# A change to a kernel

A Trainium2 kernel in raw Bass. Each change is traced through the code before it is run; then its result is given, and at the end why.

## The inputs

From the reference program:

~~~python
kernel_name = 'mk_hybrid_d1_jaxref_r4_0cc6c8'
~~~

The reference program's inputs, by name, type and shape:

~~~text
L0_attn_a_hidden_states: float32 [4, 1024, 512]
L0_attn_a_Wq: float32 [512, 512]
L0_attn_a_Wk: float32 [512, 512]
L0_attn_a_Wv: float32 [512, 512]
L0_attn_a_Wo: float32 [512, 512]
L0_attn_a_gamma: float32 [32]
L0_attn_a_beta: float32 [32]
L0_attn_b_Wqkv_w: float32 [576, 512]
L0_attn_b_Wqkv_b: float32 [576]
L0_attn_b_out_w: float32 [512, 512]
L0_attn_b_out_b: float32 [512]
L0_ffn_W_gate: float32 [16, 512]
L0_ffn_W_qkv: float32 [1536, 512]
~~~

## The kernel

This version passes the check below. Parts that the changes do not touch are left out, as marked.

~~~python
from contextlib import ExitStack
import concourse.bass as bass
from concourse import mybir
F32 = mybir.dt.float32
BF16 = mybir.dt.bfloat16
ALU = mybir.AluOpType
ACT = mybir.ActivationFunctionType
AX_X = mybir.AxisListType.X
P = 128
B, T, C = 4, 1024, 512
HEADS, D = 16, 32
HG = P // D
NG = HEADS // HG
KC = C // P
NT = T // P
CHUNK = 512
NC = T // CHUNK
TPC = CHUNK // P
EPS = 1e-5
SCALE = float(D) ** -0.5
MASKED = -1.0e30
DMA = 16
SLOTS = 5
# ... lines 24 to 29 stand in the diff
    (0, "A", [(0, 0, 512, 0)]),
    (0, "A", [(1, 128, 384, 0), (3, 384, 128, 384)]),
    (0, "A", [(2, 256, 256, 0)]),
    (1, "B", [(0, 0, 512, 0)]),
    (1, "B", [(1, 0, 512, 0)]),
    (1, "B", [(2, 0, 512, 0)]),
    (1, "B", [(3, 0, 512, 0)]),
    (1, "C", [(4, 0, 512, 0)]),
    (1, "C", [(5, 128, 384, 0), (7, 384, 128, 384)]),
    (1, "C", [(6, 256, 256, 0)]),
]
NKB = len(KEY_BURSTS)
# ... lines 42 to 59 left out
HALVES = 2 * NKB
# ... lines 61 to 63 left out
SUMS_AT = (15, 9)
WEIGHT = {"keys": 1.3, "rows": 1.2, "av": 3.2, "sm": 1.1, "q": 3.5, "q2": 3.5, "k2": 3.5, "kvar": 0.9, "v2": 3.5,
          "ln": 0.9, "gt": 1.9, "gtt": 0.9, "kall": 3.5, "vall": 3.5, "kt": 0.9, "ks": 3.5, "vs": 1.9, "vst": 0.9,
          "mxt": 0.3, "rs": 0.9, "rw": 0.9}
PIECES = {"av": 4, "q": KC, "q2": KC, "k2": KC, "v2": 2, "ks": KC, "kall": KC, "vall": KC}
KEYS_TAKEN = {512: 1.25, 256: 0.85}
ROWS_TAKEN = {P * n: (masked, plain) for n, masked, plain in ((1, 0.95, 0.4), (2, 1.2, 0.65), (3, 1.45, 0.95), (4, 1.75, 1.25))}
UNITS = ("av", "sm", "q", "q2", "k2", "kvar", "v2", "ln", "gt", "gtt", "kall", "vall", "kt", "ks", "vs", "vst",
         "mxt", "rs", "rw", "out")
def parts_of(part):
    bursts = [n for n, burst in enumerate(KEY_BURSTS) if burst[1] == part]
    products = sorted((kb, q0, width, n, col) for n in bursts for kb, q0, width, col in KEY_BURSTS[n][2])
    return bursts, products
def norm_events(s, between):
    head = [("load", s, t) for t in range(TILES)], [("stats", s, t) for t in range(TILES)]
# ... lines 79 to 86 stand in the diff
    return [("k2", ph, 0), ("k2", ph, 1), ("ksq", ph, 0), ("q2", ph, 0), ("ksq", ph, 1), ("q2", ph, 1), ("kvar", ph, 0), ("kvar", ph, 1)]
def keys_and_values(kind, s):
    if kind == "squared":
        values = [("v2", s, pair, n) for pair in range(2) for n in range(NT // 2)]
        between = values[0:2] + values[4:6]
        return between, values[2:4] + values[6:8] + features(4 * s), features(4 * s + 1)
    queries = [[("q", 4 * s + g, c) for c in range(NC)] for g in range(2)]
    if kind == "gated":
        first = [("gt", s, 1), ("gtt", s, 0), queries[0][0], ("gtt", s, 1), ("gate", s), ("gate_exp", s), queries[0][1], ("gate_value", s)]
        first += [("kall", s, t) for t in range(NT)]
        first.insert(len(first) - 1, ("krep", s, 0))
# ... lines 98 to 101 left out
def pieces(event, kinds):
    if event[0] == "out" and kinds[event[1]] != "gated":
        return NG
    return PIECES.get(event[0], 1)
def in_pieces(events, kinds):
    return [e for event in events for e in [("more", event)] * (pieces(event, kinds) - 1) + [event]]
def weight(event, kinds):
    if event[0] == "more":
        return weight(event[1], kinds)
    if event[0] == "out":
        return (0.9 if kinds[event[1]] == "gated" else 3.5) / pieces(event, kinds)
# ... lines 113 to 123 stand in the diff
    at = [[] for _ in range(HALVES)]
    room = [KEYS_TAKEN[sum(p[2] for p in KEY_BURSTS[h // 2][2])] for h in range(HALVES)]
    more = ph + 1 < NG * len(kinds) and kinds[(ph + 1) // NG] != "squared"
    for k in range(NKB):
        at[2 * k].append(("keys", ph, k))
        if more and k < NRB:
            at[2 * k + 1].append(("rows", ph + 1, k))
            room[2 * k + 1] = taken(k)
    if kinds[s] != "squared":
        at[0].append(("split", ph, 1))
        at[3].append(("mxt", ph, 1))
# ... lines 135 to 148 left out
    for part in ("C", "A", "B"):
        of = ph - 1 if part == "C" else ph
# ... lines 151 to 155 left out
    for c in range(NC):
        of = ph - c
        if of < 0:
            continue
        at[SUMS_AT[c]].append(("sm", of, c))
        for event, later in sums_done(kinds[of // NG], of, c):
            at[SUMS_AT[c] + later].append(event)
    return at, room
def since(event):
    event = event[1] if event[0] == "more" else event
    if event[0] in ("q", "q2", "k2"):
        return (event[1] % NG + 1) * HALVES if event[1] % NG < 2 else 0
    if event[0] == "v2":
        return 2 * HALVES + 3 if event[2] else 3
    return 0
def mixed(one, other, kinds):
    load = [sum(weight(e, kinds) for e in part) or 1.0 for part in (one, other)]
    done, events, left = [0.0, 0.0], [], [list(one), list(other)]
    while left[0] or left[1]:
        x = 0 if not left[1] or left[0] and done[0] / load[0] <= done[1] / load[1] else 1
        done[x] += weight(left[x][0], kinds)
        events.append(left[x].pop(0))
    return events
# ... lines 179 to 185 stand in the diff
        for e, _, until in queue:
            ahead += weight(e, kinds)
            until = max(until, n + 1)
# ... lines 189 to 197 stand in the diff
    placed, ended, begun = [], set(), []
    def end(e):
        if e in begun:
            begun.remove(e)
        ended.add(e)
        placed.append(e)
    for e in events:
        if e[0] == "more" and e[1] in ended or e in ended:
            continue
        of = e[1] if e[0] == "more" else e
        if of[0] in UNITS and of not in begun:
# ... lines 209 to 216 left out
def banks_of(events):
    unit, of_bank, last, begun = {}, [0, 0], [-1, -2], {}
    for n, e in enumerate(events):
        of = e[1] if e[0] == "more" else e
        if of[0] not in UNITS:
            continue
        if of not in unit:
            bank = min((b for b in range(2) if b not in begun.values()), key=lambda b: last[b])
# ... lines 225 to 230 left out
def plan(kinds):
    stages = len(kinds)
    soft = kinds[0] != "squared"
    between, first, rest = keys_and_values(kinds[0], 0)
    head, steps = norm_events(0, [])
    events = head[0] + [("own_weights",)] + head[1] + [e for step in steps for e in step] + between + first
    if soft:
        rows = [("rows", 0, k) for k in range(NRB)]
        for n in range(max(len(rows), len(rest))):
            events += rows[n:n + 1] + rest[n:n + 1]
            if n == 3:
                events += [("mxr", 0, 0), ("split", 0, 0)]
            if n == 6:
                events.append(("mxt", 0, 0))
        events.append(("mxr", 0, 1))
    else:
        events += rest
    for s in range(stages):
        phases = [phase(kinds, NG * s + g) for g in range(NG)]
        halves = [h for at, _ in phases for h in at]
# ... lines 251 to 258 stand in the diff
            head, steps = norm_events(s + 1, [])
            behind = outs[half:]
            merged = []
            for t in range(NT // 2):
                of = next((n for n, e in enumerate(behind) if e[0] == "out"), len(behind) - 1) + 1
                merged += steps[t] + behind[:of]
                behind = behind[of:]
            merged += behind
            later = []
            for t in range(NT // 2):
                later += between[t:t + 1] + steps[NT // 2 + t]
# ... lines 270 to 292 stand in the diff
    events += [("av", last, "C"), ("sm", last, 1)] + [e for e, _ in sums_done(kinds[-1], last, 1)]
    events += parted(tail[early:])
    return two_banks(events)
class Count:
    def __init__(self):
        self.n = 0
    def next(self):
        self.n += 1
        return self.n
class Signals:
    def __init__(self, nc, ctx):
        self.all = []
        def sem(name):
            self.all.append(ctx.enter_context(nc.semaphore(name)))
            return self.all[-1]
        self.loaded = sem("loaded")
        self.built = sem("built")
        self.cleared = sem("cleared")
        self.vector_step = sem("vector_step")
        self.pool_step = sem("pool_step")
        self.tile_in = [sem(f"tile_in{n}") for n in range(TILES)]
        self.rest_in = [sem(f"rest_in{n}") for n in range(TILES)]
        self.stored = [sem(f"stored{n}") for n in range(TILES)]
        self.variance = sem("variance")
        self.normed = sem("normed")
        self.work_ready = [sem(f"work_ready{n}") for n in range(2)]
        self.work_free = [sem(f"work_free{n}") for n in range(2)]
        self.keys_scored = sem("keys_scored")
        self.probs_ready = sem("probs_ready")
        self.probs_masked = sem("probs_masked")
        self.probs_added = sem("probs_added")
        self.rows_scored = sem("rows_scored")
        self.maxima_ready = sem("maxima_ready")
        self.row_max = sem("row_max")
        self.max_split = sem("max_split")
        self.logits_ready = sem("logits_ready")
# ... lines 329 to 336 stand in the diff
        self.key_scales = sem("key_scales")
        self.biased = sem("biased")
        self.summed = sem("summed")
        numbers = [s.num for s in self.all]
        self.range = range(min(numbers), max(numbers) + 1)
        assert len(self.range) == len(self.all)
def make_constants(nc, ctx, sg):
    def sb(name, shape, dt=F32):
        return ctx.enter_context(nc.sbuf_tensor(name, shape, dt))
    k = {
        "ident": sb("ident", [P, P]),
# ... lines 348 to 358 left out
    with nc.Block() as block:
        @block.gpsimd
        def _(pool):
            pool.memset(k["ident"][:], 0.0).then_inc(sg.built, 1)
# ... lines 363 to 377 left out
            pool.affine_select(out=k["head_mean"][:], in_=k["head_mean"][:], compare_op=ALU.is_ge, fill=0.0, base=0,
                               pattern=[[-D, HG], [0, D]], channel_multiplier=1).then_inc(sg.built, 1)
            pool.wait_ge(sg.built, 7)
            pool.affine_select(out=k["head_mean"][:], in_=k["head_mean"][:], compare_op=ALU.is_ge, fill=0.0,
                               base=D - 1, pattern=[[D, HG], [0, D]], channel_multiplier=-1).then_inc(sg.built, 1)
# ... lines 383 to 390 left out
def prepare_squared(nc, sg, k, psum, w, dram):
    with ExitStack() as ctx:
        def sb(name, shape, dt=F32):
            return ctx.enter_context(nc.sbuf_tensor(name, shape, dt))
# ... lines 395 to 400 left out
        def _(sp):
            for i in range(HG):
                sp.dma_start(gamma[D * i:D * i + D, :], dram["gamma"].rearrange("(d a) -> d a", a=1)).then_inc(sg.loaded, DMA)
                sp.dma_start(beta[D * i:D * i + D, :], dram["beta"].rearrange("(d a) -> d a", a=1)).then_inc(sg.loaded, DMA)
            for n in ("wq", "wk"):
                sp.dma_start(raw[n][:], dram[n].rearrange("(g p) c -> p g c", p=P)).then_inc(sg.loaded, DMA)
        @block.vector
        def _(dve):
            dve.wait_ge(sg.loaded, everything)
# ... lines 410 to 419 left out
        def _(pe):
            pe.wait_ge(sg.loaded, everything)
# ... lines 422 to 433 left out
def act_buffers(nc, ctx, soft):
    tag = "soft" if soft else "squared"
    def sb(name, shape, dt=F32):
        return ctx.enter_context(nc.sbuf_tensor(f"{name}_{tag}", shape, dt))
# ... lines 438 to 440 left out
        "stats": sb("stats", [P, NT, 6]),
# ... lines 442 to 452 left out
    if soft:
        m["k"] = sb("k", [P, 2, T])
        m["v"] = sb("v", [P, 2, NT, D])
        m["maxima"] = sb("maxima", [P, 2, HG, NT, 2])
        m["minus_max"] = sb("minus_max", [P, NC, TPC, HG])
        m["rest_max"] = sb("rest_max", [P, TPC, HG])
        m["shift_cols"] = sb("shift_cols", [P, NC, TPC, HG, D], BF16)
        m["shift"] = sb("shift", [P, 2, NC, CHUNK], BF16)
        m["logit_parts"] = m["v_parts"] = sb("side_parts", [P, NC, CHUNK])
        for name in ("raw_logits", "logits", "g_exp", "is_max", "chosen", "gate"):
            m[name] = sb(name, [P, NT, HEADS])
        for name in ("logit_max", "exp_sum", "top", "best"):
            m[name] = sb(name, [P, NT])
        m["picking"] = sb("picking", [P, 2, C])
# ... lines 467 to 474 stand in the diff
        m["key_square"] = sb("key_square", [P, NC, CHUNK])
        m["query_square"] = sb("query_square", [P, NC, CHUNK])
        m["key_var"] = sb("key_var", [P, NC, TPC, HG])
        m["key_scale"] = sb("key_scale", [P, NG, NT, HG])
    return m
def act_program(nc, sg, k, psum, m, weights, stages, source, result, dram):
    kinds = [kind for kind, _ in stages]
    soft = kinds[0] != "squared"
    events = plan(kinds)
    unit = banks_of(events)
    bursts = [e for e in events if e[0] in ("keys", "rows")]
    burst_number = {e: n for n, e in enumerate(bursts)}
    of_kind = {}
# ... lines 488 to 494 stand in the diff
    def kind_of(s):
        return kinds[s]
    def w_of(s):
        return weights[kinds[s]]
    def bank(e):
        return unit[e][0]
    def wait_work(eng, e):
        eng.wait_ge(sg.work_ready[bank(e)], unit[e][1] + 1)
    def wait_free(eng, e):
        eng.wait_ge(sg.work_free[bank(e)], unit[e][1] + 1)
    def score_bank(e, i):
        return 2 + 2 * ((2 * burst_number[e] + i // 2) % 3) + i % 2
    def score_pair(e, a):
        first = score_bank(e, 2 * a)
# ... lines 509 to 512 left out
        before = NKB * ph + n - SLOTS
# ... lines 514 to 523 left out
    def tile_of(tensor, t):
        return tensor[:, P * t:P * t + P]
    def rows_of(dram, s, t):
        return dram[stages[s][1], P * t:P * t + P, :]
    def masks_until(ph, part, n=None):
# ... lines 529 to 536 left out
    def own_in(eng, known):
        if "weights" not in known:
            known.add("weights")
            eng.wait_ge(sg.loaded, DMA * own_weights)
    with nc.Block() as block:
        @block.sync
        def _(sp):
            stores = [Count() for _ in range(TILES)]
            for e in events:
                u = e[0]
                if u == "load":
                    _, s, t = e
                    if t >= TILES:
                        wait_work(sp, ("ln", s, t - TILES))
                    elif s:
                        wait_work(sp, ("ln", s - 1, NT - TILES + t))
                    if s >= B:
                        sp.wait_ge(sg.stored[t % TILES], DMA * (NT // TILES) * (s - B + 1))
                    sp.dma_start(m["tiles"][:, t % TILES, :], rows_of(source, s, t)).then_inc(sg.tile_in[t % TILES], DMA)
                elif u == "own_weights" and not soft:
                    sp.dma_start(weights["squared"]["wv"], load_rows(dram["squared"]["wvT"])).then_inc(sg.loaded, DMA)
                    sp.dma_start(weights["squared"]["wo"], load_rows(dram["squared"]["woT"])).then_inc(sg.loaded, DMA)
                elif u == "own_weights":
                    w, mqa, bias = weights["mqa"], dram["mqa"], dram["mqa"]["bqkv"]
                    sp.dma_start(w["wq"][:], load_rows(mqa["wqT"])).then_inc(sg.loaded, DMA)
                    sp.dma_start(w["wk"][:], load_rows(mqa["wk4T"])).then_inc(sg.loaded, DMA)
                    sp.dma_start(w["wv"][:], load_rows(mqa["wvT"])).then_inc(sg.loaded, DMA)
                    sp.dma_start(w["wo"], load_rows(mqa["woT"])).then_inc(sg.loaded, DMA)
                    for g in range(NG):
# ... lines 566 to 572 stand in the diff
                    for name, unit_of in (("wq", ("q2", last, NC - 1)), ("wk", ("k2", last, NC - 1)),
                                          ("wv", ("v2", len(stages) - 1, 1, NT // 2 - 1))):
                        wait_work(sp, unit_of)
                        at = ("wq", "wk", "wv").index(name)
                        sp.dma_start(weights["gated"][name], load_rows(dram["gated"]["wqkvT"][:, C * at:C * at + C])).then_inc(sg.loaded, DMA)
                    sp.dma_start(weights["gated"]["wg"][:, :, 0:HEADS], load_rows(dram["gated"]["wgateT"])).then_inc(sg.loaded, DMA)
                elif u == "rload":
                    _, s, t = e
                    if stores[t % TILES].n:
                        sp.wait_ge(sg.stored[t % TILES], DMA * stores[t % TILES].n)
                    sp.dma_start(m["rest"][:, t % TILES, :], rows_of(source, s, t)).then_inc(sg.rest_in[t % TILES], DMA)
                elif u == "out":
                    _, s, t = e
                    if kind_of(s) == "gated":
                        sp.wait_ge(sg.summed, earlier("out", e, "gated") + 1)
                    else:
                        wait_free(sp, e)
                    stores[t % TILES].next()
                    sp.dma_start(rows_of(result, s, t), m["rest"][:, t % TILES, :]).then_inc(sg.stored[t % TILES], DMA)
            for n in range(TILES):
                sp.wait_ge(sg.stored[n], DMA * stores[n].n)
            if not soft:
                sp.wait_ge(sg.loaded, DMA * (own_weights + NEXT_WEIGHTS))
        @block.gpsimd
        def _(pool):
            steps = Count()
            known = set()
            def then(ins):
                ins.then_inc(sg.pool_step, 1)
                pool.wait_ge(sg.pool_step, steps.next())
            if soft:
                for c in range(NC):
                    pool.memset(m["shift_cols"][:, c].rearrange("p t i d -> p (t i d)"), 0.0).then_inc(sg.cleared, 1)
                pool.wait_ge(sg.cleared, NC)
            for e in events:
                u = e[0]
                if u == "stats":
                    _, s, t = e
                    pool.wait_ge(sg.variance, place[e] + 1)
# ... lines 612 to 625 left out
                elif u == "add":
# ... lines 627 to 631 left out
                    if n in (1, 4):
                        if ph:
                            wait_work(pool, ("sm", ph - 1, c))
# ... lines 635 to 647 left out
                elif u == "split":
                    _, ph, c = e
                    pool.wait_ge(sg.row_max, place[e] + 1)
# ... lines 651 to 657 left out
                    then(pool.tensor_tensor(left, left, cols[:, :, :, 1], ALU.subtract))
                    pool.tensor_copy(cols[:, :, :, 2], left).then_inc(sg.max_split, 1)
                    pool.wait_ge(sg.max_split, place[e] + 1)
                elif u == "krep":
                    _, s, c = e
                    pool.wait_ge(sg.picked, place["kall", s, TPC * c + TPC - 1] + 1)
# ... lines 664 to 675 stand in the diff
                    if ph:
                        wait_work(pool, ("kvar", ph - 1, c))
                    keys = k_of(ph)[:, CHUNK * c:CHUNK * c + CHUNK]
                    pool.tensor_tensor(m["key_square"][:, c], keys, keys, ALU.mult).then_inc(sg.key_squares, 1)
                elif u == "qsq":
                    _, ph, c = e
                    wait_free(pool, ("q2", ph, c))
                    if ph:
                        wait_work(pool, ("sm", ph - 1, c))
                    queries = m["q"][:, ph % NG, CHUNK * c:CHUNK * c + CHUNK]
                    pool.tensor_tensor(m["query_square"][:, c], queries, queries, ALU.mult).then_inc(sg.query_squares, 1)
                elif u == "kvar":
# ... lines 688 to 691 left out
                    pool.tensor_tensor(m["key_scale"][:, ph % NG, TPC * c:TPC * c + TPC, :].rearrange("p t i -> p (t i)"),
                                       m["key_var"][:, c].rearrange("p t i -> p (t i)"), k["minus_half"][:], ALU.pow)\
                        .then_inc(sg.key_scales, 1)
                elif u == "out":
                    _, s, t = e
                    x = m["rest"][:, t % TILES, :]
                    loads = DMA * (2 * s + t // TILES + 1)
                    if kind_of(s) == "gated":
# ... lines 700 to 706 stand in the diff
                    x = m["rest"][:, t % TILES, :]
                    pool.wait_ge(sg.rest_in[t % TILES], DMA * (2 * s + t // TILES + 1))
                    pool.tensor_tensor(x, x, weights["mqa"]["bo"][:], ALU.add).then_inc(sg.biased, 1)
        @block.scalar
        def _(act):
            known = set()
            def take_out(e, out, source, bias=None):
                if bias is not None and soft:
                    own_in(act, known)
                wait_work(act, e)
                if bias is None:
                    ins = act.activation(out, source, ACT.Copy)
                else:
                    ins = act.activation(out, source, ACT.Identity, bias=bias)
                ins.then_inc(sg.work_free[bank(e)], 1)
            for e in events:
                u = e[0]
                if u == "keys":
# ... lines 725 to 728 left out
                    if not soft and n == 0:
                        act.wait_ge(sg.key_scales, NC * (ph + 1))
# ... lines 731 to 742 left out
                elif u == "ln":
                    _, s, t = e
                    if s and t == 0:
                        wait_work(act, ("q" if soft else "q2", 4 * s - 1, NC - 1))
                    take_out(e, m["xnT"][:, :, P * t:P * t + P], work[:, bank(e), :].rearrange("p (kc q) -> p kc q", kc=KC))
                elif u == "q":
                    _, ph, c = e
                    s, g = divmod(ph, NG)
                    take_out(e, m["q"][:, ph % NG, CHUNK * c:CHUNK * c + CHUNK], work[:, bank(e), :],
                             weights["mqa"]["bq"][:, g:g + 1] if kind_of(s) == "mqa" else None)
                elif u in ("q2", "k2"):
                    _, ph, c = e
                    take_out(e, m[u[0]][:, ph % NG, CHUNK * c:CHUNK * c + CHUNK], work[:, bank(e), :],
                             weights["squared"]["feature_bias"][:, 0:1])
                elif u in ("kt", "ks"):
                    _, s, c = e
                    take_out(e, m["k"][:, s % 2, CHUNK * c:CHUNK * c + CHUNK], work[:, bank(e), :],
                             weights["mqa"]["bk"][:, 0:1] if u == "ks" else None)
# ... lines 761 to 767 stand in the diff
                elif u == "mxt":
                    _, ph, c = e
                    take_out(e, m["shift"][:, ph % 2, c], work[:, bank(e), :].bitcast(BF16)[:, 0:CHUNK])
                elif u == "av" and e[2] != "C":
                    _, ph, part = e
                    c = "AB".index(part)
                    if ph >= Y_RING and part == "A":
                        wait_work(act, ("out", (ph - Y_RING) // NG, NT - 1))
                    take_out(e, y_of(ph)[:, CHUNK * c:CHUNK * c + CHUNK], work[:, bank(e), :])
                elif u == "sm":
                    _, ph, c = e
                    if ph:
                        if soft:
                            wait_work(act, ("rs", ph - 1, c))
                        else:
                            act.wait_ge(sg.normalized, place["nrm", ph - 1, c] + 1)
                    take_out(e, m["sums"][:, c], work[:, bank(e), :], None if soft else k["eps2"][:, 0:1])
        @block.vector
        def _(dve):
            steps = Count()
            known = set()
            def then(ins):
                ins.then_inc(sg.vector_step, 1)
                dve.wait_ge(sg.vector_step, steps.next())
            def each(x):
                return x[:, :, None].broadcast_to([P, NT, HEADS])
            def pick(e, weight_of, out):
# ... lines 795 to 798 left out
                some = m["picking"][:, n % 2, :].rearrange("p (d h) -> p d h", h=HEADS)
                dve.tensor_tensor(some, work[:, bank(e), :].rearrange("p (d h) -> p d h", h=HEADS),
                                  weight_of[:, t, None, :].broadcast_to([P, D, HEADS]), ALU.mult)\
                    .then_inc(sg.work_free[bank(e)], 1)
                wait_free(dve, e)
                dve.tensor_reduce(out, some, AX_X, ALU.add).then_inc(sg.picked, 1)
            for e in events:
# ... lines 806 to 822 left out
                elif u == "mxr":
                    _, ph, c = e
                    dve.wait_ge(sg.maxima_ready, 2 * (of_kind["rows", ph, 2 if c == 0 else NRB - 1] + 1))
                    if place[e] >= NC:
                        dve.wait_ge(sg.max_split, place[e] - NC + 1)
# ... lines 828 to 830 left out
                elif u == "stats":
                    _, s, t = e
                    dve.wait_ge(sg.tile_in[t % TILES], DMA * (2 * s + t // TILES + 1))
# ... lines 834 to 841 left out
                elif u == "gtt":
# ... lines 843 to 847 left out
                    ins.then_inc(sg.work_free[bank(e)], 1)
                elif u == "gate":
# ... lines 850 to 855 left out
                    dve.wait_ge(sg.logits_ready, place[e] + 1)
# ... lines 857 to 859 left out
                elif u == "gate_value":
                    dve.wait_ge(sg.gate_exp, sum(o[1] < e[1] for o in order["gate"]) + 1)
                    then(dve.reduce_sum(m["exp_sum"][:], m["g_exp"][:], AX_X))
                    then(dve.reciprocal(m["top"][:], m["exp_sum"][:]))
                    then(dve.tensor_tensor(m["gate"][:], m["chosen"][:], each(m["top"]), ALU.mult))
                elif u == "kall":
                    _, s, t = e
                    before = [o for o in unit if o[0] == "kt" and o[1] < s and o[2] == t // TPC]
# ... lines 868 to 870 left out
                elif u == "vall":
                    _, s, t = e
                    if s >= 2 and t == 0:
                        wait_work(dve, ("av", NG * (s - 2) + NG - 1, "C"))
                    pick(e, m["gate"], m["v"][:, s % 2, t, :])
                elif u == "vst":
                    _, s, c = e
# ... lines 878 to 890 stand in the diff
                    if 2 * s + pair >= V_RING:
                        wait_work(dve, ("av", 2 * (2 * s + pair - V_RING) + 1, "C"))
                    dve.tensor_copy(m["v"][:, (2 * s + pair) % V_RING, 2 * n:2 * n + 2, :], work[:, bank(e), :].rearrange("p (t c) -> p t c", t=2))\
                        .then_inc(sg.work_free[bank(e)], 1)
                elif u == "kvar":
                    _, ph, c = e
                    wait_work(dve, e)
                    if place[e] >= NC:
                        dve.wait_ge(sg.key_scales, place[e] - NC + 1)
                    dve.tensor_scalar(m["key_var"][:, c], work[:, bank(e), 0:HG * TPC].rearrange("p (t i) -> p t i", i=HG), EPS, float(D),
                                      ALU.add, ALU.mult).then_inc(sg.work_free[bank(e)], 1)
                elif u == "av" and e[2] == "C":
# ... lines 903 to 906 left out
                    dve.tensor_tensor(out, work[:, bank(e), :], out, ALU.add).then_inc(sg.work_free[bank(e)], 1)
                elif u == "nrm":
                    _, ph, c = e
                    part = "AC"[c]
                    wait_free(dve, ("sm", ph, c))
# ... lines 912 to 915 left out
                elif u == "rs":
                    _, ph, c = e
                    s, g = divmod(ph, NG)
                    wait_work(dve, e)
                    columns = work[:, bank(e), :].rearrange("p (t i d) -> p t i d", i=HG, d=D)[:, :, :, 0]
                    if kind_of(s) == "gated":
                        dve.reciprocal(m["inverse"][:, s % 2, TPC * c:TPC * c + TPC, HG * g:HG * g + HG], columns)\
                            .then_inc(sg.work_free[bank(e)], 1)
# ... lines 924 to 930 stand in the diff
                    out = y_of(ph)[:, CHUNK * c:CHUNK * c + CHUNK]
                    wait_work(dve, e)
                    wait_free(dve, ("av", ph, "AC"[c]))
                    dve.tensor_tensor(out, work[:, bank(e), :], out, ALU.mult).then_inc(sg.work_free[bank(e)], 1)
                elif u == "out":
                    _, s, t = e
                    wait_work(dve, e)
# ... lines 938 to 947 stand in the diff
                    else:
                        if kind_of(s) == "mqa":
                            dve.wait_ge(sg.biased, earlier("out", e, "mqa") + 1)
                        else:
                            dve.wait_ge(sg.rest_in[t % TILES], DMA * (2 * s + t // TILES + 1))
                        dve.tensor_tensor(x, work[:, bank(e), :], x, ALU.add).then_inc(sg.work_free[bank(e)], 1)
        @block.tensor
        def _(pe):
            known = set()
            begun = {}
# ... lines 958 to 963 left out
            def free(e):
                if unit[e][1] and e not in begun:
                    pe.wait_ge(sg.work_free[bank(e)], unit[e][1])
                return work[:, bank(e), :]
            def ready(e, ins):
                if not opening:
                    ins.then_inc(sg.work_ready[bank(e)], 1)
            def need(e):
                if e not in known:
                    known.add(e)
                    wait_free(pe, e)
# ... lines 975 to 995 left out
            for event in events:
# ... lines 997 to 1037 left out
                elif u == "sm":
                    _, ph, c = e
                    out = free(e)
                    if not soft:
                        pe.wait_ge(sg.query_squares, place["qsq", ph, c] + 1)
# ... lines 1043 to 1048 left out
                    if final:
                        pe.wait_ge(sg.probs_ready, 2 * (of_kind["keys", ph, NKB - 1] + 1))
                        pe.wait_ge(sg.probs_masked, masks_until(ph, "C"))
                        for x, (kb, q0, width, n, col) in enumerate(parts_of("C")[1]):
                            for i in range(HG):
                                ins = pe.matmul(out[D * i:D * i + D, q0:q0 + width], k["ones"][:], slot(ph, n)[:, i, col:col + width],
                                                start=False, stop=(x == len(parts_of("C")[1]) - 1 or not soft), skip_group_check=not soft)
                    ready(e, ins)
                elif u == "av":
                    _, ph, part = e
                    s, g = divmod(ph, NG)
                    numbers, products = parts_of(part)
                    out = free(e)
                    pe.wait_ge(sg.probs_ready, 2 * (of_kind["keys", ph, numbers[-1]] + 1))
                    if part != "B":
                        pe.wait_ge(sg.probs_masked, masks_until(ph, part))
                    if g == 0 and soft:
# ... lines 1066 to 1072 stand in the diff
                    for x, (kb, q0, width, n, col) in share(products, e, opening):
                        for i in range(HG):
                            if soft:
                                left = m["v"][:, s % 2, kb, :]
                            else:
                                left = m["v"][:, v_of(ph), kb, P * (g % 2) + D * i:P * (g % 2) + D * i + D]
# ... lines 1079 to 1128 left out
                elif u == "kvar":
                    _, ph, c = e
                    out = free(e)
                    pe.wait_ge(sg.key_squares, place["ksq", ph, c] + 1)
# ... lines 1133 to 1136 left out
                elif u == "kt":
                    _, s, c = e
                    out = free(e)
                    pe.wait_ge(sg.replicated, place["krep", s, c] + 1)
# ... lines 1141 to 1143 left out
                elif u == "mxt":
                    _, ph, c = e
                    out = free(e).bitcast(BF16)
                    pe.wait_ge(sg.max_split, place["split", ph, c] + 1)
                    for t in range(TPC):
                        ins = pe.transpose(tile_of(out, t), m["shift_cols"][:, c, t].rearrange("p i d -> p (i d)"), k["ident16"][:])
                    ready(e, ins)
                elif u == "rs":
                    _, ph, c = e
                    out = free(e)
                    need(("sm", ph, c))
                    for t in range(TPC):
                        ins = pe.transpose(tile_of(out, t), tile_of(m["sums"][:, c], t), k["ident"][:])
                    ready(e, ins)
# ... lines 1158 to 1166 stand in the diff
                    out = free(e)
                    for g in range(NG):
                        ph = NG * s + g
                        if kind_of(s) == "gated":
                            need(("av", ph, "AC"[t // TPC]))
                        elif kind_of(s) == "mqa":
                            need(("rw", ph, t // TPC))
                        else:
                            pe.wait_ge(sg.normalized, place["nrm", ph, t // TPC] + 1)
                    for g, _ in share(range(NG), e, opening):
                        y = tile_of(y_of(NG * s + g), t)
                        if kind_of(s) == "gated":
                            ins = pe.transpose(tile_of(out, g), y, k["ident"][:])
# ... lines 1180 to 1182 left out
    nc.all_engine_barrier(sems_to_clear=sg.range)
def build(nc, dram, out):
    with ExitStack() as ctx:
        sg = Signals(nc, ctx)
        psum = ctx.enter_context(nc.psum_tensor("banks", [P, 8, CHUNK], F32))
        k = make_constants(nc, ctx, sg)
# ... lines 1189 to 1198 stand in the diff
                    return own.enter_context(nc.sbuf_tensor(name, shape, F32))
                if stages is FIRST_ACT:
                    w = {"wq": wide[0][:], "wk": wide[1][:], "wv": wide[2][:], "wo": wide[3][:],
                         "feature_bias": plain("feature_bias", [P, 1])}
                    prepare_squared(nc, sg, k, psum, w, dram["squared"])
                    act_program(nc, sg, k, psum, act_buffers(nc, own, False), {"squared": w, "gated": gated}, stages, dram["x"], out, dram)
                else:
# ... lines 1206 to 1212 stand in the diff
    import concourse.bacc as bacc
    from concourse.bass_utils import run_bass_kernel_spmd
    def a(name):
        return np.asarray(inputs[f"L0_{name}"])
    def heads_inside(wt):
        return wt.reshape(C, HEADS, D).transpose(0, 2, 1).reshape(C, C)
    mqa, gated = a("attn_b_Wqkv_w").T, a("ffn_W_qkv").T
# ... lines 1220 to 1239 left out
~~~

## The check

Each version is built for the chip and then run in the instruction-level simulator with its race detector on. The run must end, and the outputs must be finite and agree with the reference within bounds. A version can fail by a data race, a semaphore race, a deadlock, NaN or inf, wrong values, a read of memory that it has not written, or a refusal by the build. The simulator fills memory that was never written with NaN and refuses most reads of bytes that still belong to an earlier tile.

## Change 1, to the kernel above

~~~diff
--- before.py
+++ after.py
@@ -24,6 +24,7 @@
 TILES = 4
 Y_RING = 6
 V_RING = 3
+SCALED = 4
 FIRST_ACT = [("squared", b) for b in range(B)]
 SECOND_ACT = [(kind, b) for kind in ("gated", "mqa", "gated") for b in range(B)]
 KEY_BURSTS = [
@@ -79,8 +80,8 @@
     steps = []
     for t in range(NT):
         steps.append([("ln", s, t)] + [("load", s, t + TILES)] * (t + TILES < NT))
-        if t >= 2 and t + 2 < NT:
-            steps[-1].append(("stats", s, t + 2))
+        if t and t + 3 < NT:
+            steps[-1].append(("stats", s, t + 3))
     between = [between[n::NT] for n in range(NT)] if len(between) > NT else [between[n:n + 1] for n in range(NT)]
     return head, [steps[t] + between[t] for t in range(NT)]
 def features(ph):
@@ -113,11 +114,16 @@
     return WEIGHT.get(event[0], 0.0) / pieces(event, kinds)
 def taken(n):
     return sum(ROWS_TAKEN[P * blocks][0 if p == t // TPC else 1] for t, p, blocks, col in ROW_BURSTS[n]) + 0.15
+def sprinkled(work, some):
+    placed, first = list(work), len(work) // 3
+    for n in reversed(range(len(some))):
+        placed.insert(first + (len(work) - first) * n // len(some), some[n])
+    return placed
 def sums_done(kind, ph, c):
     if kind == "gated":
         return [(("rs", ph, c), 2)]
     if kind == "mqa":
-        return [(("rs", ph, c), 2), (("widen", ph, c), 3), (("rw", ph, c), 4)]
+        return [(("rs", ph, c), 2), (("rw", ph, c), 4)]
     return [(("nrm", ph, c), 2)]
 def phase(kinds, ph):
     s = ph // NG
@@ -179,7 +185,14 @@
 def spread(kinds, halves, rooms, work):
     fixed = [sum(weight(e, kinds) for e in h if e[0] not in ("keys", "rows")) for h in halves]
     queue = [(e, since(e), until) for part, until in work for e in part]
-    events, carry = [], 0.0
+    events, carry, begun = [], 0.0, set()
+    def lay(n):
+        e = queue.pop(n)[0]
+        events.append(e)
+        if e[0] == "more":
+            begun.add(e[1])
+        begun.discard(e)
+        return weight(e, kinds)
     for n, h in enumerate(halves):
         events += h
         pace, ahead = 0.0, 0.0
@@ -189,9 +202,15 @@
             pace = max(pace, (ahead + sum(fixed[n:until])) / sum(rooms[n:until]))
         room = carry + pace * rooms[n] - fixed[n]
         least = 1.0 if any(e[0] == "av" or e[0] == "more" for e in h) else 0.5
+        sums_next = n + 1 < len(halves) and any(e[0] == "sm" for e in halves[n + 1])
+        if sums_next:
+            for of in list(begun):
+                while of in begun:
+                    room -= lay(next(x for x, (e, _, _) in enumerate(queue) if e == of or e[0] == "more" and e[1] == of))
         while queue and queue[0][1] <= n and (least * weight(queue[0][0], kinds) <= room or queue[0][2] <= n + 1):
-            room -= weight(queue[0][0], kinds)
-            events.append(queue.pop(0)[0])
+            if sums_next and queue[0][0][0] == "more" and queue[0][2] > n + 1:
+                break
+            room -= lay(0)
         carry = max(room, 0.0) if queue and queue[0][1] <= n else 0.0
     return events + [e for e, _, _ in queue]
 def two_banks(events):
@@ -251,8 +270,7 @@
         rooms = [x for _, room in phases for x in room]
         outs = [("out", s - 1, t) for t in range(NT)] if s else []
         if s:
-            outs = [("rload", s - 1, t) for t in range(TILES)] + [e for t in range(NT) for e in
-                                                                 [("out", s - 1, t)] + [("rload", s - 1, t + TILES)] * (t + TILES < NT)]
+            outs = [e for t in range(NT) for e in [("out", s - 1, t)] + [("rload", s - 1, t + TILES)] * (t + TILES < NT)]
         half = next((n for n, e in enumerate(outs) if e == ("out", s - 1, TPC)), 0)
         if s + 1 < stages:
             between, first, rest = keys_and_values(kinds[s + 1], s + 1)
@@ -270,23 +288,24 @@
             later += between[NT // 2:]
         else:
             head, merged, later, first, rest = ([], []), outs[half:], [], [], []
+        head = ([("rload", s - 1, t) for t in range(TILES)] * (s > 0) + head[0], head[1])
         def parted(part):
             return in_pieces(part, kinds)
         if kinds[s] == "squared":
             own = [features(4 * s + 2), features(4 * s + 3)]
-            work = [(head[0], 1), (mixed(parted(outs[:half]), parted(own[0]), kinds), 2 * HALVES - 2), (parted(own[1]), 3 * HALVES - 2)]
+            work = [(head[0], 1), (sprinkled(mixed(parted(outs[:half]), parted(own[0]), kinds), head[1]), 2 * HALVES - 2), (parted(own[1]), 3 * HALVES - 2)]
             if s == stages - 1:
                 work.append(([("next_weights",)], 3 * HALVES - 2))
         else:
             own = [[("q", 4 * s + g, c) for c in range(NC)] for g in (2, 3)]
-            work = [(head[0], 1), (parted(own[0]), HALVES - 2), (mixed(parted(outs[:half]), parted(own[1]), kinds), 2 * HALVES - 2)]
+            work = [(head[0], 1), (sprinkled(parted(own[0]), head[1]), HALVES - 2), (mixed(parted(outs[:half]), parted(own[1]), kinds), 2 * HALVES - 2)]
         if s == stages - 1:
             tail = [("rload", s, t) for t in range(TILES)]
             for t in range(NT):
                 tail += [("out", s, t)] + [("rload", s, t + TILES)] * (t + TILES < NT)
             early = tail.index(("out", s, TPC))
             halves[-2] += parted(tail[:early])
-        work += [(head[1], 2 * HALVES - 2), (parted(merged), 2 * HALVES + 6), (parted(later + first), (3 if kinds[s + 1:s + 2] != ["squared"] else NG) * HALVES - 2),
+        work += [(parted(merged), 2 * HALVES + 6), (parted(later + first), (3 if kinds[s + 1:s + 2] != ["squared"] else NG) * HALVES - 2),
                  (parted(rest), NG * HALVES)]
         events += spread(kinds, halves, rooms, work)
     last = NG * stages - 1
@@ -329,8 +348,6 @@
         self.gate_exp = sem("gate_exp")
         self.picked = sem("picked")
         self.replicated = sem("replicated")
-        self.biased_values = sem("biased_values")
-        self.widened = sem("widened")
         self.normalized = sem("normalized")
         self.key_squares = sem("key_squares")
         self.query_squares = sem("query_squares")
@@ -467,8 +484,7 @@
         m["k_token"] = sb("k_token", [P, NT, HG, D])
         m["inverse"] = sb("inverse", [P, 2, NT, HEADS])
         m["few_inverse"] = sb("few_inverse", [P, TPC, HG])
-        m["wide_inverse"] = sb("wide_inverse", [P, TPC, HG, D])
-        m["scaled_out"] = sb("scaled_out", [P, 2, C])
+        m["scaled_out"] = sb("scaled_out", [P, SCALED, C])
     else:
         m["k"] = sb("k", [P, NG, T])
         m["v"] = sb("v", [P, V_RING, NT, 2 * P])
@@ -488,7 +504,7 @@
     for e in bursts:
         of_kind[e] = sum(o[0] == e[0] for o in of_kind)
     order = {name: [e for e in events if e[0] == name] for name in
-             ("load", "rload", "stats", "out", "mxr", "split", "krep", "vst", "ksq", "qsq", "kvar", "nrm", "rs", "widen", "rw", "gate")}
+             ("load", "rload", "stats", "out", "mxr", "split", "krep", "vst", "ksq", "qsq", "kvar", "nrm", "rs", "rw", "gate")}
     order["picks"] = [e for e in events if e[0] in ("kall", "vall")]
     place = {e: n for name in order for n, e in enumerate(order[name])}
     work = psum[:, 0:2]
@@ -566,7 +582,7 @@
                         sp.dma_start(w["bq"][:, g:g + 1], bias[P * g:P * g + P].rearrange("(p a) -> p a", a=1)).then_inc(sg.loaded, DMA)
                     for i in range(HG):
                         sp.dma_start(w["bk"][D * i:D * i + D, :], bias[C:C + D].rearrange("(d a) -> d a", a=1)).then_inc(sg.loaded, DMA)
-                    sp.dma_start(w["bv"][:], bias[C + D:C + 2 * D].partition_broadcast(P)).then_inc(sg.loaded, DMA)
+                    sp.dma_start(w["bv"][0:D, :], bias[C + D:C + 2 * D].rearrange("(d a) -> d a", a=1)).then_inc(sg.loaded, DMA)
                     sp.dma_start(w["bo"][:], mqa["bout"].partition_broadcast(P)).then_inc(sg.loaded, DMA)
                 elif u == "next_weights":
                     last = NG * len(stages) - 1
@@ -664,12 +680,6 @@
                     some = slice(TPC * c, TPC * c + TPC)
                     pool.tensor_copy(m["k_token"][:, some, 1:HG, :],
                                      m["k_token"][:, some, 0:1, :].broadcast_to([P, TPC, HG - 1, D])).then_inc(sg.replicated, 1)
-                elif u == "widen":
-                    wait_free(pool, ("rs", *e[1:]))
-                    if place[e]:
-                        wait_work(pool, ("rw", *order["widen"][place[e] - 1][1:]))
-                    pool.tensor_copy(m["wide_inverse"][:], m["few_inverse"][:, :, :, None].broadcast_to([P, TPC, HG, D]))\
-                        .then_inc(sg.widened, 1)
                 elif u == "ksq":
                     _, ph, c = e
                     wait_free(pool, ("k2", ph, c))
@@ -700,7 +710,7 @@
                         n = earlier("out", e, "gated")
                         wait_free(pool, e)
                         pool.wait_ge(sg.rest_in[t % TILES], loads)
-                        pool.tensor_tensor(x, x, m["scaled_out"][:, n % 2, :], ALU.add).then_inc(sg.summed, 1)
+                        pool.tensor_tensor(x, x, m["scaled_out"][:, n % SCALED, :], ALU.add).then_inc(sg.summed, 1)
                 elif u == "rload" and kind_of(e[1]) == "mqa":
                     _, s, t = e
                     own_in(pool, known)
@@ -761,7 +771,7 @@
                 elif u == "gt":
                     take_out(e, m["logit_parts"][:, e[2]], work[:, bank(e), :])
                 elif u == "vs":
-                    take_out(e, m["v_parts"][:, e[2]], work[:, bank(e), :])
+                    take_out(e, m["v_parts"][:, e[2]], work[:, bank(e), :], weights["mqa"]["bv"][:, 0:1])
                 elif u == "gate_exp":
                     act.wait_ge(sg.logits_ready, sum(o[1] < e[1] for o in order["gate"]) + 1)
                     act.activation(m["g_exp"][:], m["logits"][:], ACT.Exp).then_inc(sg.gate_exp, 1)
@@ -878,13 +888,9 @@
                     if s >= 2 and c == 0:
                         wait_work(dve, ("av", NG * (s - 2) + NG - 1, "C"))
                     out = m["v"][:, s % 2, TPC * c:TPC * c + TPC, :]
-                    own_in(dve, known)
                     wait_work(dve, e)
                     ins = dve.tensor_reduce(out, work[:, bank(e), :].rearrange("p (t r d) -> p t d r", r=KC, d=D), AX_X, ALU.add)
                     ins.then_inc(sg.work_free[bank(e)], 1)
-                    wait_free(dve, e)
-                    dve.tensor_tensor(out, out, weights["mqa"]["bv"][:, None, :].broadcast_to([P, TPC, D]), ALU.add)\
-                        .then_inc(sg.biased_values, 1)
                 elif u == "v2":
                     _, s, pair, n = e
                     wait_work(dve, e)
@@ -924,7 +930,7 @@
                     else:
                         n = earlier("rs", e, "mqa")
                         if n:
-                            dve.wait_ge(sg.widened, n)
+                            wait_work(dve, order["rw"][n - 1])
                         dve.reciprocal(m["few_inverse"][:], columns).then_inc(sg.work_free[bank(e)], 1)
                 elif u == "rw":
                     _, ph, c = e
@@ -938,10 +944,10 @@
                     x = m["rest"][:, t % TILES, :]
                     if kind_of(s) == "gated":
                         n = earlier("out", e, "gated")
-                        if n >= 2:
-                            dve.wait_ge(sg.summed, n - 1)
+                        if n >= SCALED:
+                            dve.wait_ge(sg.summed, n - SCALED + 1)
                         wait_free(dve, ("rs", NG * s + NG - 1, t // TPC))
-                        dve.tensor_tensor(m["scaled_out"][:, n % 2, :].rearrange("p (h d) -> p h d", d=D),
+                        dve.tensor_tensor(m["scaled_out"][:, n % SCALED, :].rearrange("p (h d) -> p h d", d=D),
                                           work[:, bank(e), :].rearrange("p (h d) -> p h d", d=D),
                                           m["inverse"][:, s % 2, t, :, None].broadcast_to([P, HEADS, D]), ALU.mult)\
                             .then_inc(sg.work_free[bank(e)], 1)
@@ -1066,7 +1072,8 @@
                         if kind_of(s) == "gated":
                             pe.wait_ge(sg.picked, place["vall", s, NT - 1] + 1)
                         else:
-                            pe.wait_ge(sg.biased_values, place["vst", s, NC - 1] + 1)
+                            for half in range(NC):
+                                need(("vst", s, half))
                     if not soft:
                         for n in range(NT // 2):
                             need(("v2", s, g // 2, n))
@@ -1158,9 +1165,11 @@
                 elif u == "rw":
                     _, ph, c = e
                     out = free(e)
-                    pe.wait_ge(sg.widened, place["widen", ph, c] + 1)
+                    need(("rs", ph, c))
                     for t in range(TPC):
-                        ins = pe.transpose(tile_of(out, t), m["wide_inverse"][:, t].rearrange("p i d -> p (i d)"), k["ident"][:])
+                        for i in range(HG):
+                            ins = pe.matmul(tile_of(out[D * i:D * i + D, :], t), m["few_inverse"][:, t, i:i + 1].broadcast_to([P, D]), k["ident"][:],
+                                            start=True, stop=True)
                     ready(e, ins)
                 elif u == "out":
                     _, s, t = e
@@ -1189,10 +1198,12 @@
         wide = [ctx.enter_context(nc.sbuf_tensor(f"wide{n}", [P, KC, C], F32)) for n in range(4)]
         gated = {"wq": wide[0][:], "wk": wide[1][:], "wv": wide[2][:],
                  "wg": ctx.enter_context(nc.sbuf_tensor("g_wg", [P, KC, D], F32))}
+        bv = ctx.enter_context(nc.sbuf_tensor("bv", [P, 1], F32))
         with nc.Block() as block:
             @block.gpsimd
             def _(pool):
                 pool.memset(gated["wg"][:], 0.0)
+                pool.memset(bv[:], 0.0)
         for stages in (FIRST_ACT, SECOND_ACT):
             with ExitStack() as own:
                 def plain(name, shape):
@@ -1206,7 +1217,7 @@
                     w = {"gated": gated,
                          "mqa": {"wq": plain("m_wq", [P, KC, C]), "wk": plain("m_wk", [P, KC, P]), "wv": plain("m_wv", [P, KC, D]),
                                  "wo": wide[3][:], "bq": plain("bq", [P, NG]), "bk": plain("bk", [P, 1]),
-                                 "bv": plain("bv", [P, D]), "bo": plain("bo", [P, C])}}
+                                 "bv": bv[:], "bo": plain("bo", [P, C])}}
                     act_program(nc, sg, k, psum, act_buffers(nc, own, True), w, stages, out, out, dram)
 def kernel(**inputs):
     import numpy as np
~~~

### Trace

1. Inventory of the diff.
 - `SCALED = 4`, a ring depth for `scaled_out`.
 - `norm_events`: stats for tiles 4..7 move one step earlier.
 - `sprinkled` is new. `sums_done` loses `widen`.
 - `spread`: `lay`, `begun`, finishing of begun units before `sm`, and a `break`.
 - `plan`: the first four `rload` go into `head[0]`, and the head's stats are sprinkled into earlier work.
 - Semaphores `biased_values` and `widened` are removed. Buffer `wide_inverse` is removed, and `scaled_out` becomes [P,4,512].
 - `order` loses `widen`. The `bv` DMA becomes a [32,1] column. The pool's `widen` branch is removed.
 - The gated `out` uses `n % SCALED` on Pool and DVE. `vs` is evacuated with a bias. `vst` loses its add and its `own_in`.
 - `rs` waits on `rw`. `av` waits on `vst`. `rw` becomes 16 matmuls.
 - `bv` becomes a persistent [P,1] buffer with a memset.

2. Tiles and stats. Step 0 gives ln0, load4; step 1 gives ln1, load5, stats4; step 4 gives ln4, stats7; later steps have none. Does stats4 precede its load? load4 is in step 0, stats4 in step 1, and load7 (step 3) comes before stats7 (step 4). DVE also waits `sg.tile_in[t % TILES]` at `DMA * (2 * s + t // TILES + 1)`. At most four stats are ahead of their ln, as the head already had. Any smaller ring in the stats lines is left out of the listing.

3. `sprinkled`. With 12 work items and 4 stats, first = 4 and the insert points are 10, 8, 6, 4, taken in reverse, so stats0..3 stay in order. Their loads are in `head[0]`, due at 1, in front of them in the queue. The merged steps with ln come later in the queue. All `q` of the stage still precede ln(s+1,0), since `own[1]` precedes `merged`. With empty `some` nothing is inserted.

4. `spread`. Can `lay` lose or reorder a piece of one unit? `begun` gains `e[1]` on each `more` and drops the unit on its final event. The inner loop takes the first queue entry that is that unit or its `more`, so pieces keep their order and the final event ends the loop. The entries jumped over are entries of the other list of `mixed` or a sprinkled stats, which do not feed it. An `rload` or `ksq` that follows its unit in its own list still follows it. The `break` stops only a `more` whose `until` is above n+1, so deadlines hold, and `events + [e for e, _, _ in queue]` keeps leftovers. The set's iteration order can vary between two begun units, but either order is valid.

5. `rload`. At stage s, `rload(s-1, 0..3)` follows half 0. Are the stores of s-2 issued? They were merged in stage s-1, due by 2*HALVES+6 of that stage, so `stores[t % TILES].n` counts them and SP waits for them. The rows read are from `source`, and the same SP queue already waited at `load(s-1,t)` for the stores of stage s-1-B. For mqa, Pool's bias order stays 0,1,2,3, then 4.. after each out, which matches `earlier("out", e, "mqa") + 1`. The waits point only at earlier events. For s=0, `* (s > 0)` gives an empty list. `half` is now 8: four outs and four rloads, then out 4.

6. `scaled_out`. For n = 0..3 DVE has no wait. n = 4 writes slot 0 and waits `summed >= 1`, which is Pool's add for n=0. n = 5 waits 2, and n = 63 waits 60. Does Pool read the same slot? It uses `n % SCALED` after `wait_free(pool, e)`. The slot's reuse is covered.

7. `rs`/`rw`. `few_inverse` is a single buffer. DVE writes it on rs n after `wait_work(dve, order["rw"][n - 1])`, the PE's last matmul of rw n-1. Is rw n-1 earlier in the events? Sums at 15 and 9 give rs at 17 and 11 and rw at 19 and 13. At the tail, the last rs is gated and writes `inverse`, not `few_inverse`. So no cycle arises. PE waits `need(("rs", ph, c))`, whose `work_free` increment sits on the reciprocal. `order["rw"]` holds only mqa entries, so its index agrees with `earlier("rs", e, "mqa")`.

8. The new matmuls. lhsT is `few_inverse[:, t, i:i+1]` broadcast to [128,32], rhs is the identity [128,128], and out is partitions 32i..32i+31, columns 128t.. of one bank. The result at [m, n] is few_inverse[n,t,i], the value the former transpose gave. Does `start=True` on t=1 damage t=0? The Trainium skill's page "PSUM — Partial Sum Buffer" states that such a matmul clears bits, not data, over the bank and its quadrants, and nothing accumulates here. Output starts 0/32/64/96 suit the column tiles. Completion: "TensorE: Matmul & The Clock Gate" states that matmuls finish in program order, so the one increment on the last covers all 16. The zero step in this stationary operand, in its one free dimension, is an ordinary access-pattern step. The sums are positive, so no infinity multiplies the identity's zeros.

9. `bv`. The memset writes 0 to 128 partitions in the opening block, beside the `wg` memset, and the DMA later fills partitions 0..31. ACT reads `bv[:, 0:1]` after `own_in(act, known)`, reached because bias is not None and `soft`. Is the DMA count changed? It is one DMA replaced by one, so `own_weights` stands. `vst` sums r=4 groups of 32 columns after the transpose. Group 0 carries the bias and the others add 0, so v has it once. Partitions 32..127 hold zeros, not NaN.

10. Waits lost with blocks. DVE's `own_in` guarded only its read of the old `bv`, which is gone. PE replaces `biased_values` with `need(("vst", s, half))` for both halves, whose increment is now on the only write of `m["v"]`. The wait for the old readers, `av` of stage s-2, remains. Pool's `widen` waits guarded only its copy of `few_inverse` into `wide_inverse`. No printed use of the removed names remains, and the semaphore range stays contiguous.

11. Space. The soft part gains 4096 B for `scaled_out`, loses 2048 B for `wide_inverse` and 128 B for the old `bv`, and adds a 4-byte `bv` column, so about 2 KiB net. The printed buffers are large, but several declarations are left out, so the total cannot be formed.

12. Weighing. No fault follows from the printed lines. The riskiest new access is `few_inverse` read directly by the `rw` matmuls. It is closed by `need(("rs", ph, c))` one way and `wait_work(dve, order["rw"][n - 1])` the other. The reordered plan keeps every wait pointing backwards. What remains open is SBUF space and the hidden stats lines. The forecast is a pass.

Verdict before the run: it passes the check (chance of passing: 82 in 100).

### Result

The version deadlocked.

~~~text
DeadlockException: Deadlock detected!
simulate(): machine quiescent with 10 timeline(s) still parked — deadlock:
  Core 0: ACT waits for PE, PE waits for ACT.
  Core 0: ACT is stuck at I-13760 (Activation, kernel.py:728): work_ready1 (Sem120) is 61 and must be >= 62. PE I-24876 (Matmult, kernel.py:1094) would add 1, but comes 4 instructions after I-24872, where PE is stuck; 415 more instructions would add to it.
  Core 0: PE is stuck at I-24872 (EventSemaphore, just before kernel.py:1094): work_free1 (Sem122) is 60 and must be >= 61. ACT I-13760 (Activation, kernel.py:728) would add 1, but ACT is stuck at it; 416 more instructions would add to it.
  Core 0: SP is stuck at I-8506 (DMACopy, kernel.py:607): summed (Sem140) is 4 and must be >= 5. PL I-9540 (TensorTensor, kernel.py:713) would add 1, but comes 1 instruction after I-9539, where PL is stuck; 59 more instructions would add to it.
  Core 0: DVE is stuck at I-18207 (TensorTensor, kernel.py:950): work_free0 (Sem121) is 59 and must be >= 60. ACT I-13768 (Activation, kernel.py:728) would add 1, but comes 4 instructions after I-13760, where ACT is stuck; 415 more instructions would add to it.
  Core 0: PL is stuck at 
~~~

## Trying a fix

DVE is stuck at kernel.py:950, the gated out, on work_free0 59 of 60: its wait_free for rs of the last phase. With summed at 4 this is out(0, 4..7), needing rs(3, 1). DVE frees that rs itself, so the plan has put out before it; the out holds bank 1, where PE needs work_free1 61 and ACT work_ready1 62. The Pool line is cut. rs(3, 1) stands in half 9 + 2 = 11 of the next stage, but since() gives out 0. The new lay loop finishes begun units in half 8 and its debt is dropped by max(room, 0.0), which likely pulls merged work before half 11. A repair must hold out with t >= TPC until its sums; for mqa, rw stands at 13. since() covers all kinds and keeps the new packing.

~~~diff
--- before.py
+++ after.py
@@ -174,4 +174,6 @@
     if event[0] == "v2":
         return 2 * HALVES + 3 if event[2] else 3
+    if event[0] == "out" and event[2] >= TPC:
+        return SUMS_AT[1] + 4
     return 0
 def mixed(one, other, kinds):
~~~

Each half's own events are laid before the queue, so from half 13 on rs at 11, nrm at 11 and rw at 13 all precede the later outs, in every kind. The hold ends well before the deadline 2 * HALVES + 6. It can delay queue entries behind it and shift bank choices, and a fault in the left-out lines, in the broadcast matmuls or in SBUF space may have been hidden. The ordering fault itself should be gone. Chance of passing: 77 in 100.

The patched version passed the check.

The run confirms that the deadlock is gone and that no second fault fails the check; the patched version was not run on a chip. The patch cures the order. For mqa the hold ends exactly where `rw` stands, while gated and squared outs could go from half 11, so they and the queue behind them may wait two halves longer. That the `lay` loop pulled the out forward is only likely. The pace lines of `spread` are printed, but `ROW_BURSTS` and parts of `phase`, which feed them, are left out, and no run tested the loop alone.

## Why change 1 failed

An engine that runs in order never passes a wait that its own later instruction must satisfy, so `spread` has to lay each out after the sums it waits on. Before change 1 only the pace kept outs 4 to 7 late enough. A chip would hang too (not run): the program's waits cannot be met, and the Trainium skill's page "Debugging Trainium Hangs" names such waits as a cause.

The trace in hindsight. Step 4 went wrong. It tested the order of pieces and that "deadlines hold", the latest place of an event, but never the earliest. Step 5 said "The waits point only at earlier events" of the `rload` waits, which the message does not contradict; step 12 stretched it to the whole plan, with no check of `out` against `rs`, and that is false.

The printed code had the comparison: `sums_done` fixes the half of each `rs`, while `outs[half:]` starts with out 4 in `merged`, which had an upper bound, `2 * HALVES + 6`, and no lower one. A change to `room` and `carry` was therefore a change to what kept that out late.

Step 7 placed `rs` and `rw` at halves 11 and 13, but used them only for the `few_inverse` buffer. Its treatment of `rs` against `rw` stands, and the patched version passed with the matmuls and buffers of steps 6, 8 and 9 as change 1 left them.

To carry over. When a change alters how a planner paces work into one shared event order, check each moved unit's earliest possible place against the last event it waits on, as well as its deadline. An in-order engine never passes a wait whose count can be reached only with its own later increment.
